# A change to a kernel

A Trainium2 kernel in raw Bass. Each change is traced through the code before it is run; then its result is given, and at the end why.

## The inputs

From the reference program:

~~~python
kernel_name = 'mk_conv_seq_d1_conv_nhwc128_r4_9134ee'
~~~

The reference program's inputs, by name, type and shape:

~~~text
x: float32 [8, 16, 128, 32]
L0_conv_g1: float32 [32]
L0_conv_b1: float32 [32]
L0_conv_qkv_w: float32 [32, 96]
L0_conv_qkv_b: float32 [96]
L0_conv_rpb: float32 [441, 4]
L0_conv_proj_w: float32 [32, 32]
L0_conv_proj_b: float32 [32]
L0_conv_g2: float32 [32]
L0_conv_b2: float32 [32]
L0_conv_fc1_w: float32 [32, 128]
L0_conv_fc1_b: float32 [128]
L0_conv_fc2_w: float32 [128, 32]
L0_conv_fc2_b: float32 [32]
~~~

## The kernel

This version passes the check below. Parts that the changes do not touch are left out, as marked.

~~~python
from contextlib import ExitStack
import concourse.bass as bass
from concourse import mybir
B, H, W, C = 8, 16, 128, 32
HEADS, HD = 4, 8
WH, WW, SHIFT = 4, 32, 2
TOK = WH * WW
GW = W // WW
NG = H // WH
WPI = GW * NG
NWIN = B * WPI
NGRP = B * NG
F = 4 * C
HTOK = HEADS * TOK
IMG = WPI * C
SCALE = HD ** -0.5
EPS = 1e-5
NPART = 3
SLOT_PARTS = ((0, 0, 0, 1, 1, 2), (0, 1, 2, 0, 1, 0))
NSLOT = len(SLOT_PARTS[0])
KROWS = HD * NSLOT
MROWS = 2
HALF = WPI // 2 * TOK
_WIDTHS = dict(g1=1, b1=1, g2=1, b2=1, qkb=1, qks=1, fc1b=1, fc2b=1, colscale=128, wqk=256, wv=128,
               ident=128, flip=128, vb=128, wp=128, sel=HEADS * HD + HEADS, pb=C, mask=3 * 128, w1=GW * F, w2=C)
PCOL, _at = {}, 0
for _n, _w in _WIDTHS.items():
    PCOL[_n] = (_at, _at + _w)
    _at += _w
NPCOL = _at
ONES_BF16 = 1 + 0x3F80 / 2 ** 23
LEAD = 8
EXP_LAG, AV_LAG = 3, 4
HEAD_STEPS = 8
POOL_WINDOWS = (1, 3, 5, 7, 9, 13, 15)
NPROB = 8
LOOPS = 3
BODY = 2 * WPI
TAIL_STEPS = 8
def swin_kernel(nc, x, params, rel1, rel2, scratch, out):
    fp32, bf16 = mybir.dt.float32, mybir.dt.bfloat16
    ALU, ACT, AX = mybir.AluOpType, mybir.ActivationFunctionType, mybir.AxisListType
    with ExitStack() as ctx:
        def sb(name, shape, dt=fp32):
            return ctx.enter_context(nc.sbuf_tensor(name, shape, dt))
        def sem(name):
            return ctx.enter_context(nc.semaphore(name))
        X = sb("X", [128, NWIN * C])
        par = sb("par", [128, NPCOL])
        def P(name):
            a, b = PCOL[name]
            return par[:, a:b]
# ... lines 53 to 58 left out
        w1 = sb("w1_s", [128, GW * F])
# ... lines 60 to 62 left out
        f_bias = sb("f_bias", [128, 1])
        neghalf = sb("neghalf", [128, WPI])
        q_rows = sb("q_rows", [128, 2, HEADS * WPI * TOK], bf16)
        k_rows = sb("k_rows", [128, 2, HEADS * WPI * TOK], bf16)
        parts = sb("parts", [128, 2, NPART, 2 * 512], bf16)
# ... lines 68 to 76 left out
        yT = sb("yT", [128, 2, 512])
# ... lines 78 to 80 left out
        m_mid = sb("m_mid", [HEADS * GW, 2, 128], bf16)
        prob = sb("prob", [128, NPROB, HTOK])
        oT = sb("oT", [128, 2, 512])
        rec = sb("rec", [128, GW * HEADS])
        onorm = sb("onorm", [128, 128])
        onT = sb("onT", [128, 128])
        hT = prob
        mT2 = sb("mT2", [128, 512])
        res = sb("res", [128, 2, IMG])
        def bank(name):
            return ctx.enter_context(nc.psum_tensor(name, [128, 512], fp32))
        ps1 = [bank("ps1a"), bank("ps1b")]
        ps2 = [bank("ps2a"), bank("ps2b")]
        pav = bank("pav")
        pch = bank("pch")
        pst = [bank("pst0"), bank("pst1")]
        d_x0, d_x1, d_xr, d_par, d_rel = sem("d_x0"), sem("d_x1"), sem("d_xr"), sem("d_par"), sem("d_rel")
        d_scr, d_mrow, d_out = sem("d_scr"), sem("d_mrow"), [sem("d_out0"), sem("d_out1")]
        d_qk = [sem("d_qk0"), sem("d_qk1")]
        w_ready, b_ps, b_ready, rel_ready, zero_ready = (sem("w_ready"), sem("b_ps"), sem("b_ready"),
                                                         sem("rel_ready"), sem("zero_ready"))
        credits_ready, rel_ps, ident_ready = sem("credits_ready"), sem("rel_ps"), sem("ident_ready")
        sum_done, mean_done, xc_done, sq_done, var_done = (sem("sum_done"), sem("mean_done"), sem("xc_done"),
                                                           sem("sq_done"), sem("var_done"))
        veps_done, rstd_done, yn_done, xpb_done = sem("veps_done"), sem("rstd_done"), sem("yn_done"), sem("xpb_done")
        yTp_done, yT_done, qk_done, hi_done, rest_done = (sem("yTp_done"), sem("yT_done"), sem("qk_done"),
                                                          sem("hi_done"), sem("rest_done"))
        mid_done, lo_done, vp_done, va_done = sem("mid_done"), sem("lo_done"), sem("vp_done"), sem("va_done")
        s1_done, max_done = sem("s1_done"), sem("max_done")
        mT_done, mhi_done, mmid_done = sem("mT_done"), sem("mhi_done"), sem("mmid_done")
        s2_done, dve_biased = sem("s2_done"), sem("dve_biased")
        s2_copied, pool_biased = sem("s2_copied"), sem("pool_biased")
        exp_done, av_done = sem("exp_done"), sem("av_done")
        oT_done, otok_done, rec_done, on_done = sem("oT_done"), sem("otok_done"), sem("rec_done"), sem("on_done")
        onTp_done, onT_done, proj_done, x2_done = (sem("onTp_done"), sem("onT_done"), sem("proj_done"),
                                                   sem("x2_done"))
        fc1_done, gelu_done = sem("fc1_done"), sem("gelu_done")
        fc2_done, mT2_done, mlp_done, res_done = sem("fc2_done"), sem("mT2_done"), sem("mlp_done"), sem("res_done")
        CREDIT = {max_done: 2, av_done: 4, s2_done: 2 * WPI, mT_done: 2,
                  d_scr: 2 * 96, d_mrow: 2 * 32, d_qk[0]: 2 * 32, d_qk[1]: 2 * 32, lo_done: 2,
                  rest_done: 2, va_done: 2, oT_done: 1, otok_done: 2, x2_done: 1, yTp_done: 2, vp_done: 2,
                  gelu_done: 4, fc2_done: 2, mT2_done: 1, res_done: 1, mlp_done: 1,
                  d_out[0]: 16, d_out[1]: 16}
        def after(eng, s, count):
            if isinstance(count, int) and count <= 0:
                return
            eng.wait_ge(s, count + CREDIT.get(s, 0))
        def after_all(eng, *waits):
            values = [c + CREDIT.get(s, 0) for s, c in waits]
            values = [v if isinstance(v, int) else eng.to_reg(v) for v in values]
            for (s, c), v in zip(waits, values):
                if not isinstance(c, int) or c > 0:
                    eng.wait_ge(s, v)
        block = ctx.enter_context(nc.Block())
        def live(it, index, n):
            return not isinstance(it, int) or 0 <= index < n
        def staged(it, j, at, n):
            b = (j - at) // WPI + 2
            return [b] if (j - at) % WPI == 0 and b >= 2 and live(it, b, n) else []
        def drive(eng, step):
            for j in range(HEAD_STEPS):
                step(0, j)
            with eng.Fori(0, LOOPS) as it:
                for j in range(HEAD_STEPS, HEAD_STEPS + BODY):
                    step(it, j)
            for j in range(HEAD_STEPS + LOOPS * BODY, NWIN + TAIL_STEPS):
                step(0, j)
        def drive_images(eng, image):
            image(0, 0)
            with eng.Fori(0, 2) as it:
                image(it, 1)
                image(it, 2)
            for b in range(5, B + 1):
                image(0, b)
        def norm_cols(it, n):
            return img_cols(it, n % B)
        def img_cols(it, b):
            return bass.ds(it * (2 * IMG) + b * IMG, IMG)
        def win_col(jw):
            g, wx = (jw // GW) % NG, jw % GW
            return wx * NG * TOK + g * TOK
        def max_bank(k):
            return pst[(1, 1, 0, 0)[k % NG]]
        def by_pool(jw):
            return jw % WPI in POOL_WINDOWS
        def path_count(it, jw):
            same = [w for w in range(WPI) if (w in POOL_WINDOWS) == by_pool(jw)]
            return it * (2 * len(same)) + jw // WPI * len(same) + sum(w <= jw % WPI for w in same)
        def kind(jw):
            return 2 * ((jw // GW) % NG == NG - 1) + (jw % GW == GW - 1)
        @block.sync
        def _(sp):
            sp.dma_start(X[:, 0:IMG], x[:, 0:IMG]).then_inc(d_x0, 16)
            sp.dma_start(X[:, IMG:2 * IMG], x[:, IMG:2 * IMG]).then_inc(d_x1, 16)
            sp.dma_start(par[:, 0:PCOL["wp"][0]], params[:, 0:PCOL["wp"][0]]).then_inc(d_par, 16)
            sp.dma_start(par[:, PCOL["wp"][0]:], params[:, PCOL["wp"][0]:]).then_inc(d_par, 16)
            for t, src in enumerate((rel1, rel2)):
                for y in range(WH):
                    runs = bass.AP(src.tensor, (y * HEADS * WH) * (2 * WW - 1),
                                   [[1, WW], [2 * WW - 1, HEADS * WH], [1, WW]])
                    sp.dma_start(prob[WW * y:WW * (y + 1), t, :].rearrange("p (a c) -> p a c", c=WW),
                                 runs).then_inc(d_rel, 16)
            sp.dma_start(X[:, 2 * IMG:], x[:, 2 * IMG:]).then_inc(d_xr, 16)
            sp.wait_ge(credits_ready, 1)
            def scatter_parts(it, b):
                after_all(sp, (d_qk[0], it * 64 + 32 * (b - 1)), (d_qk[1], it * 64 + 32 * (b - 1)))
                for part, done in enumerate((hi_done, mid_done, lo_done)):
                    after(sp, done, it * 4 + 2 * (b + 1))
                    for qk in range(2):
                        rows = slice(64 * qk, 64 * qk + 64)
                        a, z = ((0, 3), (3, 5), (5, 6))[part if qk == 0 else NPART - 1 - part]
                        if qk:
                            src = parts[rows, b % 2, 0:z - a, :]
                        else:
                            src = parts[rows, b % 2, part:part + 1, :].to_broadcast([64, z - a, 2 * 512])
                        dst = scratch[b % 2, qk, :, :, a:z, :].rearrange("w r s n -> (w r) s n")
                        sp.dma_start(dst, src).then_inc(d_scr, 16)
            def gather_rows(it, b):
                after_all(sp, (d_scr, it * 192 + 96 * (b + 1)),
                          (s2_done, it * 32 + 16 * (b - 1)))
                for w in range(2):
                    for qk, rows in enumerate((q_rows, k_rows)):
                        dst = rows[0:KROWS, b % 2, :].rearrange("p (h w n) -> p h w n", h=HEADS, w=2)[:, :, w, :]
                        src = scratch[b % 2, qk, w].rearrange("(h d) s n -> (d s) h n", h=HEADS)
                        sp.dma_start(dst, src).then_inc(d_qk[w], 16)
            scatter_parts(0, 0)
            sp.wait_ge(zero_ready, 3)
            gather_rows(0, 0)
            scatter_parts(0, 1)
            sp.wait_ge(zero_ready, 5)
            with sp.Fori(0, LOOPS) as it:
                for b in range(2):
                    gather_rows(it, b + 1)
                    scatter_parts(it, b + 2)
            gather_rows(0, 7)
            def store(it, b):
                after(sp, res_done, it * 2 + b + 1)
                sp.dma_start(out[:, bass.ds(it * (2 * IMG) + b * IMG, IMG)], res[:, b % 2, :]).then_inc(d_out[b], 16)
            with sp.Fori(0, B // 2) as it:
                for b in range(2):
                    store(it, b)
            for b in range(2):
                after(sp, d_out[b], 16 * (B // 2))
        @block.gpsimd
        def _(pool):
# ... lines 226 to 228 left out
            pool.sem_inc(credits_ready, 5)
            pool.memset(neghalf[:], -0.5).then_inc(zero_ready, 1)
            pool.wait_ge(zero_ready, 1)
            def fill_rows(b):
                pool.memset(k_rows[:, b, :].bitcast(fp32), ONES_BF16).then_inc(zero_ready, 1)
                pool.memset(q_rows[:, b, :].bitcast(fp32), 0.0).then_inc(zero_ready, 1)
            fill_rows(0)
            def center(it, n):
                xs = X[:, norm_cols(it, n)].rearrange("p (w c) -> p w c", c=C)
                pool.wait_ge(mean_done, it * 2 + n + 1)
                pool.tensor_tensor(xc[:, n % 2, :].rearrange("p (w c) -> p w c", c=C), xs,
                                   mean[:, n % 2, :].unsqueeze(2).to_broadcast([128, WPI, C]),
                                   ALU.subtract).then_inc(xc_done, 1)
            def scale(it, n):
                v = lambda t: t[:, n % 2, :].rearrange("p (w c) -> p w c", c=C)
                pool.wait_ge(veps_done, it * 2 + n + 1)
                pool.tensor_tensor(rstd[:, n % 2, :], var[:, n % 2, :], neghalf[:], ALU.pow).then_inc(rstd_done, 1)
                pool.wait_ge(rstd_done, it * 2 + n + 1)
                after(pool, yTp_done, it * 2 + n - 1)
                pool.tensor_tensor(v(yn), v(xc), rstd[:, n % 2, :].unsqueeze(2).to_broadcast([128, WPI, C]),
                                   ALU.mult).then_inc(yn_done, 1)
            def low_part(it, b, p):
                after(pool, mid_done, it * 4 + 2 * b + p + 1)
                pool.tensor_tensor(parts[:, b % 2, 2, 512 * p:512 * (p + 1)], rest[:, p, :],
                                   parts[:, b % 2, 1, 512 * p:512 * (p + 1)], ALU.subtract).then_inc(lo_done, 1)
            def add_proj_bias(it, b):
                xs = X[:, img_cols(it, b)].rearrange("p (w c) -> p w c", c=C)
                pool.tensor_tensor(xs, xs, P("pb").unsqueeze(1).to_broadcast([128, WPI, C]),
                                   ALU.add).then_inc(xpb_done, 1)
            def bias_scores(it, j):
                pool.wait_ge(s2_copied, path_count(it, j))
                pool.tensor_tensor(prob[:, j % NPROB, :], prob[:, j % NPROB, :], rel_j[:, kind(j), :],
                                   ALU.add).then_inc(pool_biased, 1)
            pool.wait_ge(d_par, 32)
            pool.wait_ge(zero_ready, 3)
            center(0, 0)
            center(0, 1)
# ... lines 266 to 268 left out
            for p in range(2):
                low_part(0, 0, p)
            pool.wait_ge(lo_done, 2 + CREDIT[lo_done])
            fill_rows(1)
            pool.wait_ge(zero_ready, 5)
            for p in range(2):
                low_part(0, 1, p)
            pool.wait_ge(d_xr, 16)
            pool.wait_ge(rel_ready, 8)
            def step(it, j):
                b, w = j // WPI, j % WPI
                if by_pool(j) and live(it, j, NWIN):
                    bias_scores(it, j)
                if w == 3 and live(it, b + 1, B):
                    add_proj_bias(it, b + 1)
                for n in staged(it, j, 8, B + 2):
                    center(it, n)
                for n in staged(it, j, 10, B + 2):
                    scale(it, n)
                for p in range(2):
                    for n in staged(it, j, 16 + p, B):
                        low_part(it, n, p)
            drive(pool, step)
            center(0, B + 2)
            def image(it, b):
                if live(it, b + 2, B):
                    scale(it, B + b + 2)
                if live(it, b + 3, B):
                    center(it, B + b + 3)
            drive_images(pool, image)
        @block.vector
        def _(dve):
            def means(it, n):
                if n >= B:
                    after(dve, x2_done, it * 8 + NG * (n - B + 1))
                dve.tensor_reduce(ssum[:, n % 2, :], X[:, norm_cols(it, n)].rearrange("p (w c) -> p w c", c=C),
                                  AX.X, ALU.add).then_inc(sum_done, 1)
                dve.wait_ge(sum_done, it * 2 + n + 1)
                dve.tensor_scalar(mean[:, n % 2, :], ssum[:, n % 2, :], 1.0 / C, None, ALU.mult).then_inc(mean_done, 1)
            def variances(it, n):
                dve.wait_ge(sq_done, it * 2 + n + 1)
                dve.tensor_reduce(vsum[:, n % 2, :], sq[:, n % 2, :].rearrange("p (w c) -> p w c", c=C), AX.X,
                                  ALU.add).then_inc(var_done, 1)
                dve.wait_ge(var_done, it * 2 + n + 1)
                dve.tensor_scalar(var[:, n % 2, :], vsum[:, n % 2, :], 1.0 / C, EPS, ALU.mult,
                                  ALU.add).then_inc(veps_done, 1)
# ... lines 315 to 322 left out
            dve.tensor_tensor(wqk_c[:].rearrange("p (a n) -> p a n", a=2), P("wqk").rearrange("p (a n) -> p a n", a=2),
                              P("colscale").unsqueeze(1).to_broadcast([128, 2, 128]), ALU.mult).then_inc(w_ready, 1)
            dve.tensor_copy(b1wide[:], P("b1").to_broadcast([128, 128])).then_inc(w_ready, 1)
            dve.tensor_scalar(wv[:], P("wv"), P("g1"), None, ALU.mult).then_inc(w_ready, 1)
            dve.wait_ge(w_ready, 5)
            dve.tensor_scalar(wqk[:], wqk_c[:], P("g1"), None, ALU.mult).then_inc(w_ready, 1)
            dve.tensor_scalar(w1[:], P("w1"), P("g2"), None, ALU.mult).then_inc(w_ready, 1)
            dve.wait_ge(b_ps, 1)
            dve.scalar_tensor_tensor(qk_bias[:], P("qkb"), P("qks"), pst[0][:, 0:1], ALU.mult,
                                     ALU.add).then_inc(b_ready, 1)
            dve.tensor_tensor(v_bias[:], pst[0][:, 128:256], P("vb"), ALU.add).then_inc(b_ready, 1)
            dve.tensor_tensor(f_bias[:], pst[0][:, 256:257], P("fc1b"), ALU.add).then_inc(b_ready, 1)
            def remainder(it, b, p):
                after(dve, lo_done, it * 4 + 2 * (b - 1) + p + 1)
                dve.wait_ge(hi_done, it * 4 + 2 * b + p + 1)
                dve.scalar_tensor_tensor(rest[:, p, :], pst[1 - p][:], qk_bias[:],
                                         parts[:, b % 2, 0, 512 * p:512 * (p + 1)], ALU.add,
                                         ALU.subtract).then_inc(rest_done, 1)
            def values(it, b):
                dve.wait_ge(vp_done, it * 2 + b + 1 + CREDIT[vp_done])
                after(dve, av_done, it * 32 + 16 * (b - 1))
                dve.tensor_tensor(
                    va[:, b % 2, :].rearrange("p (g n c) -> p g n c", g=NG, c=32)[:, :, :, 0:HD],
                    pst[1][:].rearrange("p (g n c) -> p g n c", g=NG, c=HD),
                    v_bias[:].rearrange("p (n c) -> p n c", c=HD).unsqueeze(1).to_broadcast([128, NG, GW * HEADS, HD]),
                    ALU.add).then_inc(va_done, 1)
            def row_max(it, j):
                if j % GW == 0:
                    after(dve, mT_done, it * 8 + j // GW - 1)
                dve.wait_ge(s1_done, it * 32 + j + 1)
                dve.tensor_reduce(negm[:, (j // GW) % 2, :].rearrange("p (h w) -> p h w", h=HEADS)[:, :, j % GW],
                                  ps1[j % 2][:].rearrange("p (h n) -> p h n", h=HEADS), AX.X, ALU.max,
                                  negate=True).then_inc(max_done, 1)
            def max_parts(it, k):
                after(dve, mT_done, it * 8 + k + 1)
                after(dve, d_mrow, it * 256 + 32 * (k - 1))
                t = max_bank(k)[0:HEADS * GW, 0:128]
                dve.tensor_copy(m_hi[:, k % 2, :], t).then_inc(mhi_done, 1)
                dve.wait_ge(mhi_done, it * 8 + k + 1)
                dve.tensor_tensor(m_mid[:, k % 2, :], t, m_hi[:, k % 2, :], ALU.subtract).then_inc(mmid_done, 1)
            variances(0, 0)
            variances(0, 1)
            for p in range(2):
                remainder(0, 0, p)
            for t, dst in enumerate((rel_i, rel_j)):
                dve.wait_ge(rel_ps, t + 1)
                dve.tensor_copy(dst[:, 0, :], ps2[t][:]).then_inc(rel_ready, 1)
                for m in range(3):
                    a = PCOL["mask"][0] + 128 * m
# ... lines 372 to 385 left out
            def step(it, j):
                b, w, k, i = j // WPI, j % WPI, j // GW, j % GW
                for n in staged(it, j, 8, B + 2):
                    means(it, n)
                for n in staged(it, j, 10, B + 2):
                    variances(it, n)
                if live(it, j + LEAD, NWIN):
                    row_max(it, j + LEAD)
                if i == 0 and live(it, k + 1, NGRP):
                    max_parts(it, k + 1)
                if not by_pool(j) and live(it, j, NWIN):
                    dve.wait_ge(s2_done, it * 32 + j + 1 + CREDIT[s2_done])
                    after(dve, av_done, it * 32 + j - NPROB + 1)
                    dve.tensor_tensor(prob[:, j % NPROB, :], ps2[j % 2][:], rel_j[:, kind(j), :],
                                      ALU.add).then_inc(dve_biased, 1)
                if w == 4 and live(it, b + 1, B):
                    values(it, b + 1)
                for p in range(2):
                    for n in staged(it, j, 15 + p, B):
                        remainder(it, n, p)
                if i == 1 and live(it, k - 2, NGRP):
                    after(dve, otok_done, it * 8 + k - 1)
                    o = pch[:, 0:256].rearrange("p (w n) -> p w n", w=GW)
                    dve.reciprocal(rec[:].rearrange("p (w h) -> p w h", w=GW),
                                   o[:, :, HEADS * HD:HEADS * HD + HEADS]).then_inc(rec_done, 1)
                    dve.wait_ge(rec_done, it * 8 + k - 1)
                    dve.tensor_tensor(onorm[:].rearrange("p (w h d) -> p w h d", w=GW, h=HEADS),
                                      o[:, :, 0:HEADS * HD].rearrange("p w (h d) -> p w h d", h=HEADS),
                                      rec[:].rearrange("p (w h) -> p w h", w=GW).unsqueeze(3)
                                      .to_broadcast([128, GW, HEADS, HD]), ALU.mult).then_inc(on_done, 1)
                if i == 3 and live(it, k - 2, NGRP):
                    dve.wait_ge(proj_done, it * 8 + k - 1)
                    dve.wait_ge(xpb_done, it * 2 + (k - 2) // NG + 1)
                    xs = X[:, bass.ds(it * (2 * IMG) + (k - 2) * GW * C, GW * C)]
                    dve.tensor_tensor(xs, xs, pch[:, 0:128], ALU.add).then_inc(x2_done, 1)
            drive(dve, step)
            def mlp_out(it, b):
                after(dve, fc2_done, it * 2 + b + 1)
                after(dve, mlp_done, it * 2 + b)
                dve.tensor_scalar(mT2[:], pav[:], P("fc2b"), None, ALU.add).then_inc(mT2_done, 1)
            def add_residual(it, b):
                dve.wait_ge(mlp_done, it * 2 + b + 1 + CREDIT[mlp_done])
                after(dve, d_out[b % 2], it * 16 + 16 * (b // 2))
                dve.tensor_tensor(res[:, b % 2, :], pch[:], X[:, img_cols(it, b)], ALU.add).then_inc(res_done, 1)
            means(0, B + 2)
            def image(it, b):
                if live(it, b - 1, B):
                    mlp_out(it, b - 1)
                if live(it, b + 2, B):
                    variances(it, B + b + 2)
                if live(it, b + 3, B):
                    means(it, B + b + 3)
                if live(it, b - 1, B):
                    add_residual(it, b - 1)
            drive_images(dve, image)
        @block.scalar
        def _(act):
            act.wait_ge(credits_ready, 2)
            def copy_yT(it, b):
                act.wait_ge(yTp_done, it * 2 + b + 1 + CREDIT[yTp_done])
                if b < B + 2:
                    after(act, vp_done, it * 2 + b - 1)
                else:
                    act.wait_ge(fc1_done, it * 8 + 4 * (b - B - 1))
                act.activation(yT[:, b % 2, :], pst[0][:], ACT.Copy).then_inc(yT_done, 1)
            def high_part(it, b, p):
                act.wait_ge(qk_done, it * 4 + 2 * b + p + 1)
                after(act, d_scr, it * 192 + 96 * (b - 1))
                act.activation(parts[:, b % 2, 0, 512 * p:512 * (p + 1)], pst[1 - p][:], ACT.Identity,
                               bias=qk_bias[:]).then_inc(hi_done, 1)
            def middle_part(it, b, p):
                act.wait_ge(rest_done, it * 4 + 2 * b + p + 1 + CREDIT[rest_done])
                act.activation(parts[:, b % 2, 1, 512 * p:512 * (p + 1)], rest[:, p, :],
                               ACT.Copy).then_inc(mid_done, 1)
            def square(it, n):
                act.wait_ge(xc_done, it * 2 + n + 1)
                act.activation(sq[:, n % 2, :], xc[:, n % 2, :], ACT.Square).then_inc(sq_done, 1)
            def copy_s2(it, j):
                act.wait_ge(s2_done, it * 32 + j + 1 + CREDIT[s2_done])
                after(act, av_done, it * 32 + j - NPROB + 1)
                act.activation(prob[:, j % NPROB, :], ps2[j % 2][:], ACT.Copy).then_inc(s2_copied, 1)
            def exponential(it, j):
                act.wait_ge(pool_biased if by_pool(j) else dve_biased, path_count(it, j))
                act.activation(prob[:, j % NPROB, :], prob[:, j % NPROB, :], ACT.Exp).then_inc(exp_done, 1)
            def send_max(it, k):
                act.wait_ge(mmid_done, it * 8 + k + 1)
                g = k % NG
                for r, t in enumerate((m_hi, m_mid)):
                    dst = q_rows[KROWS + r:KROWS + r + 1, (k // NG) % 2, :] \
                        .rearrange("p (a g n) -> p a g n", g=NG, n=TOK)[:, :, g, :]
                    act.dma_start(dst, t[:, k % 2, :]).then_inc(d_mrow, 16)
            act.wait_ge(d_par, 32)
            act.activation(ident_b[:], P("ident"), ACT.Copy).then_inc(ident_ready, 1)
            square(0, 0)
            square(0, 1)
            act.wait_ge(b_ready, 3)
            for b in range(2):
                copy_yT(0, b)
                for p in range(2):
                    high_part(0, b, p)
                for p in range(2):
                    middle_part(0, b, p)
            send_max(0, 0)
            def step(it, j):
                b, w, k, i = j // WPI, j % WPI, j // GW, j % GW
                for n in staged(it, j, 9, B + 2):
                    square(it, n)
                if i == 0 and live(it, k - 2, NGRP):
                    act.wait_ge(av_done, it * 32 + GW * (k - 1) + CREDIT[av_done])
                    after(act, otok_done, it * 8 + k - 3)
                    act.activation(oT[:, k % 2, :], pav[:], ACT.Copy).then_inc(oT_done, 1)
                if i == 3 and live(it, k - 2, NGRP):
                    act.wait_ge(onTp_done, it * 8 + k - 1)
                    act.activation(onT[:], pch[:, 0:128], ACT.Copy).then_inc(onT_done, 1)
                if live(it, j - EXP_LAG, NWIN):
                    exponential(it, j - EXP_LAG)
                if by_pool(j) and live(it, j, NWIN):
                    copy_s2(it, j)
                if i == 1 and live(it, k + 1, NGRP):
                    send_max(it, k + 1)
                for n in staged(it, j, 13, B + 2):
                    copy_yT(it, n)
                for p in range(2):
                    for n in staged(it, j, 14 + p, B):
                        high_part(it, n, p)
                    for n in staged(it, j, 16 + p, B):
                        middle_part(it, n, p)
            drive(act, step)
            def gelu(it, b, w):
                act.wait_ge(fc1_done, it * 8 + 4 * b + w + 1)
                after(act, fc2_done, it * 2 + b - 1)
                act.activation(hT[:, 4 * (b % 2) + w, :], (ps1 + ps2)[w][:], ACT.Gelu,
                               bias=f_bias[:]).then_inc(gelu_done, 1)
            square(0, B + 2)
            def image(it, b):
                if live(it, b, B):
                    gelu(it, b, 0)
                    gelu(it, b, 1)
                if b + 1 >= 2 and live(it, b + 1, B):
                    copy_yT(it, B + b + 1)
                if live(it, b, B):
                    gelu(it, b, 2)
                    gelu(it, b, 3)
                if live(it, b + 3, B):
                    square(it, B + b + 3)
            drive_images(act, image)
        @block.tensor
        def _(pe):
            pe.wait_ge(credits_ready, 3)
            pe.wait_ge(w_ready, 5)
            pe.matmul(pst[0][:, 0:1], wqk_c[:, 0:128], P("b1"), start=True, stop=True)
            pe.matmul(pst[0][:, 128:256], b1wide[:], P("wv"), start=True, stop=True)
            pe.matmul(pst[0][:, 256:257], P("w1")[:, 0:128], P("b2"), start=True, stop=True).then_inc(b_ps, 1)
            def transpose_y(it, b):
                if b < B:
                    after(pe, rest_done, it * 4 + 2 * b)
                else:
                    after(pe, rest_done, 2 * B)
                    pe.wait_ge(yT_done, it * 2 + b)
                pe.wait_ge(yn_done, it * 2 + b + 1)
                for g in range(NG):
                    mm = pe.transpose(pst[0][:, 128 * g:128 * (g + 1)], yn[:, b % 2, 128 * g:128 * (g + 1)], P("ident"))
                mm.then_inc(yTp_done, 1)
            def project_qk(it, b, p, values):
                if p == 0:
                    after(pe, va_done, values)
                    after(pe, rest_done, it * 4 + 2 * b - 1)
                pe.wait_ge(yT_done, it * 2 + b + 1)
                pe.matmul(pst[1 - p][:], wqk[:, 128 * p:128 * (p + 1)], yT[:, b % 2, :], start=True,
                          stop=True).then_inc(qk_done, 1)
            def project_v(it, b, halves):
                after(pe, rest_done, halves)
                for g in range(NG):
                    mm = pe.matmul(pst[1][:, 128 * g:128 * (g + 1)], yT[:, b % 2, 128 * g:128 * (g + 1)], wv[:],
                                   start=True, stop=True)
                mm.then_inc(vp_done, 1)
            def s1(it, j):
                if (j // GW) % NG == 0 and j % 2 == 0:
                    w = (j % GW) // 2
                    after(pe, d_qk[w], it * 64 + 32 * (j // WPI + 1))
                after(pe, max_done, it * 32 + j - 1)
                c = win_col(j)
                pe.matmul(ps1[j % 2][:], ident_b[:], rel_i[:, kind(j), :], start=True, stop=False)
                for h in range(HEADS):
                    a = HALF * 2 * h + c
                    mm = pe.matmul(ps1[j % 2][:, 128 * h:128 * (h + 1)],
                                   q_rows[0:KROWS, (j // WPI) % 2, a:a + TOK],
                                   k_rows[0:KROWS, (j // WPI) % 2, a:a + TOK], start=False, stop=h == HEADS - 1)
                mm.then_inc(s1_done, 1)
            def s2(it, j):
                if j % GW == 0:
                    after(pe, d_mrow, it * 256 + 32 * (j // GW + 1))
                if j >= 2:
                    pe.wait_ge(s2_copied if by_pool(j - 2) else dve_biased, path_count(it, j - 2))
                c = win_col(j)
                for h in range(HEADS):
                    a = HALF * 2 * h + c
                    mm = pe.matmul(ps2[j % 2][:, 128 * h:128 * (h + 1)],
                                   k_rows[:, (j // WPI) % 2, a:a + TOK],
                                   q_rows[:, (j // WPI) % 2, a:a + TOK], start=True, stop=True)
                mm.then_inc(s2_done, 1)
            def av(it, j):
                k, i = j // GW, j % GW
                if i == 0:
                    after(pe, oT_done, it * 8 + k)
                    if (k % NG) == 0:
                        after(pe, va_done, it * 2 + k // NG + 1)
                after(pe, exp_done, it * 32 + j + 1)
                for h in range(HEADS):
                    a = ((j % WPI) * HEADS + h) * 32
                    mm = pe.matmul(pav[32 * h:32 * (h + 1), 128 * i:128 * (i + 1)],
                                   va[:, (j // WPI) % 2, a:a + 32], prob[:, j % NPROB, 128 * h:128 * (h + 1)],
                                   start=True, stop=True)
                mm.then_inc(av_done, 1)
            def wait_counts(s, count, total):
                pe.wait_ge(s, (min(count, total) if isinstance(count, int) else count) + CREDIT.get(s, 0))
            def transpose_max(it, k):
                b = (k - 1) // NG
                after(pe, mmid_done, it * 8 + k)
                if k % NG == 0:
                    after(pe, va_done, min(b + 2, B) if isinstance(it, int) else it * 2 + b + 2)
                elif k % NG == 1:
                    wait_counts(rest_done, it * 4 + 2 * (b + 1) + 1, 2 * B)
                elif k % NG == 2:
                    wait_counts(rest_done, it * 4 + 2 * (b + 1) + 2, 2 * B)
                    pe.wait_ge(yT_done, it * 2 + b + 2)
                pe.wait_ge(max_done, it * 32 + GW * (k + 1) + CREDIT[max_done])
                pe.transpose(max_bank(k)[0:HEADS * GW, 0:128], negm[:, k % 2, :], P("ident")).then_inc(mT_done, 1)
            pe.wait_ge(w_ready, 6)
# ... lines 615 to 617 left out
            for t in range(2):
                pe.matmul(ps2[t][:], P("flip"), prob[:, t, :], start=True, stop=True).then_inc(rel_ps, 1)
            for b in range(2):
                transpose_y(0, b)
# ... lines 622 to 624 left out
            pe.wait_ge(rel_ready, 4)
            pe.wait_ge(ident_ready, 1)
            for j in range(LEAD):
                s1(0, j)
                if j == 5:
                    transpose_max(0, 0)
            def step(it, j):
                b, w, k, i = j // WPI, j % WPI, j // GW, j % GW
                if live(it, j + LEAD, NWIN):
                    s1(it, j + LEAD)
                if w == 4 and live(it, b + 1, B):
                    pe.wait_ge(mmid_done, it * 8 + k + 1)
                    project_v(it, b + 1, it * 4 + 2 * b + 4)
                if i == 0 and live(it, k + 1, NGRP):
                    transpose_max(it, k + 1)
                if live(it, j, NWIN):
                    s2(it, j)
                if live(it, j - AV_LAG, NWIN):
                    av(it, j - AV_LAG)
                for n in staged(it, j, 13, B + 2):
                    pe.wait_ge(mmid_done, it * 8 + k + 1)
                    transpose_y(it, n)
                for p in range(2):
                    for n in staged(it, j, 14 + p, B):
                        pe.wait_ge(mmid_done, it * 8 + k + 2)
                        project_qk(it, n, p, it * 2 + n)
                if i == 1 and live(it, k - 2, NGRP):
                    after(pe, oT_done, it * 8 + k - 1)
                    after(pe, x2_done, it * 8 + k - 2)
                    for u in range(GW):
                        mm = pe.matmul(pch[:, 64 * u:64 * u + HEADS * HD + HEADS],
                                       oT[:, k % 2, 128 * u:128 * (u + 1)], P("sel"), start=True, stop=True)
                    mm.then_inc(otok_done, 1)
                if i == 2 and live(it, k - 2, NGRP):
                    pe.wait_ge(on_done, it * 8 + k - 1)
                    pe.transpose(pch[:, 0:128], onorm[:], P("ident")).then_inc(onTp_done, 1)
                if i == 3 and live(it, k - 2, NGRP):
                    pe.wait_ge(onT_done, it * 8 + k - 1)
                    pe.matmul(pch[:, 0:128], onT[:], P("wp"), start=True, stop=True).then_inc(proj_done, 1)
            drive(pe, step)
            after(pe, x2_done, NGRP)
            def fc1(it, b, w):
                if w == 0:
                    pe.wait_ge(yT_done, it * 2 + B + b + 1)
                after(pe, gelu_done, it * 8 + 4 * (b - 1) + w + 1)
                pe.matmul((ps1 + ps2)[w][:], w1[:, F * w:F * (w + 1)], yT[:, b % 2, :], start=True,
                          stop=True).then_inc(fc1_done, 1)
            def fc2(it, b):
                after(pe, gelu_done, it * 8 + 4 * (b + 1))
                after(pe, mT2_done, it * 2 + b)
                for w in range(GW):
                    mm = pe.matmul(pav[32 * w:32 * (w + 1), :], P("w2"), hT[:, 4 * (b % 2) + w, :], start=True,
                                   stop=True)
                mm.then_inc(fc2_done, 1)
            def transpose_out(it, b):
                after(pe, mT2_done, it * 2 + b + 1)
                after(pe, res_done, it * 2 + b)
                for g in range(NG):
                    mm = pe.transpose(pch[:, 128 * g:128 * (g + 1)], mT2[:, 128 * g:128 * (g + 1)], P("ident"))
                mm.then_inc(mlp_done, 1)
            def image(it, b):
                if live(it, b, B):
                    fc1(it, b, 0)
                    fc1(it, b, 1)
                if live(it, b - 1, B):
                    fc2(it, b - 1)
                if b + 1 >= 2 and live(it, b + 1, B):
                    transpose_y(it, B + b + 1)
                if live(it, b, B):
                    fc1(it, b, 2)
                if live(it, b - 1, B):
                    transpose_out(it, b - 1)
                if live(it, b, B):
                    fc1(it, b, 3)
            drive_images(pe, image)
def _to_tokens(x):
    import numpy as np
    x = np.roll(x, (-SHIFT, -SHIFT), axis=(1, 2))
    x = x.reshape(B, NG, WH, GW, WW, C).transpose(2, 4, 0, 1, 3, 5)
    return np.ascontiguousarray(x.reshape(TOK, NWIN * C))
def _from_tokens(y):
    import numpy as np
    y = y.reshape(WH, WW, B, NG, GW, C).transpose(2, 3, 0, 4, 1, 5).reshape(B, H, W, C)
    return np.ascontiguousarray(np.roll(y, (SHIFT, SHIFT), axis=(1, 2)))
def _masks():
    import numpy as np
    y, x = np.divmod(np.arange(TOK), WW)
    below, right = (y >= WH - SHIFT).astype(int), (x >= WW - SHIFT).astype(int)
    return [np.where(r[:, None] != r[None, :], -100.0, 0.0).astype(np.float32)
            for r in (right, below, 2 * below + right)]
def _pack(p):
    import numpy as np
    a = np.zeros((128, NPCOL), np.float32)
    def put(name, v):
        lo, hi = PCOL[name]
        a[:, lo:hi] = v
    for n, k in (("g1", "g1"), ("b1", "b1"), ("g2", "g2"), ("b2", "b2"), ("fc2b", "fc2_b")):
        put(n, np.tile(p[k], GW)[:, None])
    put("fc1b", p["fc1_b"][:, None])
    put("qkb", np.concatenate([np.tile(p["qkv_b"][C * qk:C * (qk + 1)], 2) for qk in range(2)])[:, None])
    scale = np.repeat([SCALE, 1.0], 2 * C).astype(np.float32)
    put("qks", scale[:, None])
    put("colscale", scale[None, :])
    put("vb", np.tile(p["qkv_b"][2 * C:], GW)[None, :])
# ... lines 729 to 734 left out
    w1, sel = (a[:, PCOL[n][0]:PCOL[n][1]] for n in ("w1", "sel"))
    for w in range(GW):
        rows = slice(C * w, C * (w + 1))
        half, half_w = w % 2, w // 2
        for qk in range(2):
# ... lines 740 to 749 left out
def _runs(rpb):
    import numpy as np
    t = rpb.T.reshape(HEADS, 2 * WH - 1, 2 * WW - 1)
    return [np.ascontiguousarray(np.stack([s[:, WH - 1 - y:2 * WH - 1 - y, :] for y in range(WH)]))
            for s in (t[:, ::-1, ::-1], t)]
def kernel(**inputs):
# ... lines 756 to 762 left out
    ins = [nc.dram_tensor(k, v.shape, mybir.dt.float32, kind="ExternalInput").ap() for k, v in arrays.items()]
    scratch = nc.dram_tensor("slots", (2, 2, 2, C, NSLOT, HALF), mybir.dt.bfloat16, kind="Internal").ap()
    out = nc.dram_tensor("y_tok", (TOK, NWIN * C), mybir.dt.float32, kind="ExternalOutput").ap()
# ... lines 766 to 769 left out
~~~

## The check

Each version is built for the chip and then run in the instruction-level simulator with its race detector on. The run must end, and the outputs must be finite and agree with the reference within bounds. A version can fail by a data race, a semaphore race, a deadlock, NaN or inf, wrong values, a read of memory that it has not written, or a refusal by the build. The simulator fills memory that was never written with NaN and refuses most reads of bytes that still belong to an earlier tile.

## Change 1, to the kernel above

~~~diff
--- before.py
+++ after.py
@@ -16,7 +16,7 @@
 SCALE = HD ** -0.5
 EPS = 1e-5
 NPART = 3
-SLOT_PARTS = ((0, 0, 0, 1, 1, 2), (0, 1, 2, 0, 1, 0))
+SLOT_PARTS = ((0, 0, 0, 1, 2, 1), (2, 1, 0, 0, 0, 1))
 NSLOT = len(SLOT_PARTS[0])
 KROWS = HD * NSLOT
 MROWS = 2
@@ -84,7 +84,7 @@
         rec = sb("rec", [128, GW * HEADS])
         onorm = sb("onorm", [128, 128])
         onT = sb("onT", [128, 128])
-        hT = prob
+        hT = k_rows[:, 0, :].bitcast(fp32).rearrange("p (w n) -> p w n", n=512)
         mT2 = sb("mT2", [128, 512])
         res = sb("res", [128, 2, IMG])
         def bank(name):
@@ -146,7 +146,6 @@
             for j in range(HEAD_STEPS + LOOPS * BODY, NWIN + TAIL_STEPS):
                 step(0, j)
         def drive_images(eng, image):
-            image(0, 0)
             with eng.Fori(0, 2) as it:
                 image(it, 1)
                 image(it, 2)
@@ -162,8 +161,10 @@
         def max_bank(k):
             return pst[(1, 1, 0, 0)[k % NG]]
         def by_pool(jw):
-            return jw % WPI in POOL_WINDOWS
+            return jw % WPI in POOL_WINDOWS and jw < NWIN - LEAD
         def path_count(it, jw):
+            if isinstance(it, int):
+                return sum(by_pool(v) == by_pool(jw) for v in range(jw + 1))
             same = [w for w in range(WPI) if (w in POOL_WINDOWS) == by_pool(jw)]
             return it * (2 * len(same)) + jw // WPI * len(same) + sum(w <= jw % WPI for w in same)
         def kind(jw):
@@ -188,12 +189,11 @@
                     after(sp, done, it * 4 + 2 * (b + 1))
                     for qk in range(2):
                         rows = slice(64 * qk, 64 * qk + 64)
-                        a, z = ((0, 3), (3, 5), (5, 6))[part if qk == 0 else NPART - 1 - part]
-                        if qk:
-                            src = parts[rows, b % 2, 0:z - a, :]
-                        else:
-                            src = parts[rows, b % 2, part:part + 1, :].to_broadcast([64, z - a, 2 * 512])
-                        dst = scratch[b % 2, qk, :, :, a:z, :].rearrange("w r s n -> (w r) s n")
+                        slots = [i for i, own in enumerate(SLOT_PARTS[qk]) if own == part]
+                        every = slots[1] - slots[0] if len(slots) > 1 else 1
+                        src = parts[rows, b % 2, part:part + 1, :].to_broadcast([64, len(slots), 2 * 512])
+                        dst = scratch[b % 2, qk, :, :, slots[0]:slots[-1] + 1:every, :] \
+                            .rearrange("w r s n -> (w r) s n")
                         sp.dma_start(dst, src).then_inc(d_scr, 16)
             def gather_rows(it, b):
                 after_all(sp, (d_scr, it * 192 + 96 * (b + 1)),
@@ -236,6 +236,8 @@
             def center(it, n):
                 xs = X[:, norm_cols(it, n)].rearrange("p (w c) -> p w c", c=C)
                 pool.wait_ge(mean_done, it * 2 + n + 1)
+                if n >= 2:
+                    pool.wait_ge(yn_done, it * 2 + n - 1)
                 pool.tensor_tensor(xc[:, n % 2, :].rearrange("p (w c) -> p w c", c=C), xs,
                                    mean[:, n % 2, :].unsqueeze(2).to_broadcast([128, WPI, C]),
                                    ALU.subtract).then_inc(xc_done, 1)
@@ -288,13 +290,18 @@
                 for p in range(2):
                     for n in staged(it, j, 16 + p, B):
                         low_part(it, n, p)
+                if j == NWIN - 2:
+                    center(0, B + 2)
+                if j == NWIN:
+                    center(0, B + 3)
+                if j == NWIN + 1:
+                    scale(0, B + 2)
             drive(pool, step)
-            center(0, B + 2)
             def image(it, b):
+                if live(it, b + 3, B):
+                    center(it, B + b + 3)
                 if live(it, b + 2, B):
                     scale(it, B + b + 2)
-                if live(it, b + 3, B):
-                    center(it, B + b + 3)
             drive_images(pool, image)
         @block.vector
         def _(dve):
@@ -403,6 +410,11 @@
                 for p in range(2):
                     for n in staged(it, j, 15 + p, B):
                         remainder(it, n, p)
+                if j == NWIN - 2:
+                    means(0, B + 2)
+                if j == NWIN:
+                    variances(0, B + 2)
+                    means(0, B + 3)
                 if i == 1 and live(it, k - 2, NGRP):
                     after(dve, otok_done, it * 8 + k - 1)
                     o = pch[:, 0:256].rearrange("p (w n) -> p w n", w=GW)
@@ -427,16 +439,13 @@
                 dve.wait_ge(mlp_done, it * 2 + b + 1 + CREDIT[mlp_done])
                 after(dve, d_out[b % 2], it * 16 + 16 * (b // 2))
                 dve.tensor_tensor(res[:, b % 2, :], pch[:], X[:, img_cols(it, b)], ALU.add).then_inc(res_done, 1)
-            means(0, B + 2)
             def image(it, b):
-                if live(it, b - 1, B):
-                    mlp_out(it, b - 1)
+                if live(it, b + 3, B):
+                    means(it, B + b + 3)
+                mlp_out(it, b - 1)
                 if live(it, b + 2, B):
                     variances(it, B + b + 2)
-                if live(it, b + 3, B):
-                    means(it, B + b + 3)
-                if live(it, b - 1, B):
-                    add_residual(it, b - 1)
+                add_residual(it, b - 1)
             drive_images(dve, image)
         @block.scalar
         def _(act):
@@ -486,6 +495,11 @@
                 for p in range(2):
                     middle_part(0, b, p)
             send_max(0, 0)
+            def gelu(it, b, w):
+                act.wait_ge(fc1_done, it * 8 + 4 * b + w + 1)
+                after(act, fc2_done, it * 2 + b - 1)
+                act.activation(hT[:, 4 * (b % 2) + w, :], (ps1 + ps2)[w][:], ACT.Gelu,
+                               bias=f_bias[:]).then_inc(gelu_done, 1)
             def step(it, j):
                 b, w, k, i = j // WPI, j % WPI, j // GW, j % GW
                 for n in staged(it, j, 9, B + 2):
@@ -503,31 +517,31 @@
                     copy_s2(it, j)
                 if i == 1 and live(it, k + 1, NGRP):
                     send_max(it, k + 1)
-                for n in staged(it, j, 13, B + 2):
+                for n in staged(it, j, 13, B + 1):
                     copy_yT(it, n)
+                if j == NWIN:
+                    copy_yT(0, B + 1)
                 for p in range(2):
                     for n in staged(it, j, 14 + p, B):
                         high_part(it, n, p)
                     for n in staged(it, j, 16 + p, B):
                         middle_part(it, n, p)
+                if j in (NWIN - 1, NWIN + 1):
+                    square(0, B + 2 + (j > NWIN))
+                if j >= NWIN + EXP_LAG and j < NWIN + EXP_LAG + GW:
+                    gelu(0, 0, j - NWIN - EXP_LAG)
             drive(act, step)
-            def gelu(it, b, w):
-                act.wait_ge(fc1_done, it * 8 + 4 * b + w + 1)
-                after(act, fc2_done, it * 2 + b - 1)
-                act.activation(hT[:, 4 * (b % 2) + w, :], (ps1 + ps2)[w][:], ACT.Gelu,
-                               bias=f_bias[:]).then_inc(gelu_done, 1)
-            square(0, B + 2)
             def image(it, b):
                 if live(it, b, B):
                     gelu(it, b, 0)
                     gelu(it, b, 1)
-                if b + 1 >= 2 and live(it, b + 1, B):
+                if live(it, b + 1, B):
                     copy_yT(it, B + b + 1)
+                if live(it, b + 3, B):
+                    square(it, B + b + 3)
                 if live(it, b, B):
                     gelu(it, b, 2)
                     gelu(it, b, 3)
-                if live(it, b + 3, B):
-                    square(it, B + b + 3)
             drive_images(act, image)
         @block.tensor
         def _(pe):
@@ -628,6 +642,17 @@
                 s1(0, j)
                 if j == 5:
                     transpose_max(0, 0)
+            def fc1(it, b, w):
+                if w == 0:
+                    pe.wait_ge(yT_done, it * 2 + B + b + 1)
+                if isinstance(it, int) and b == 0:
+                    if w < 2:
+                        after(pe, max_done, NWIN)
+                    else:
+                        pe.wait_ge(s2_copied if by_pool(NWIN - 4 + w) else dve_biased, path_count(0, NWIN - 4 + w))
+                after(pe, gelu_done, it * 8 + 4 * (b - 1) + w + 1)
+                pe.matmul((ps1 + ps2)[w][:], w1[:, F * w:F * (w + 1)], yT[:, b % 2, :], start=True,
+                          stop=True).then_inc(fc1_done, 1)
             def step(it, j):
                 b, w, k, i = j // WPI, j % WPI, j // GW, j % GW
                 if live(it, j + LEAD, NWIN):
@@ -641,9 +666,11 @@
                     s2(it, j)
                 if live(it, j - AV_LAG, NWIN):
                     av(it, j - AV_LAG)
-                for n in staged(it, j, 13, B + 2):
+                for n in staged(it, j, 13, B + 1):
                     pe.wait_ge(mmid_done, it * 8 + k + 1)
                     transpose_y(it, n)
+                if j == NWIN:
+                    transpose_y(0, B + 1)
                 for p in range(2):
                     for n in staged(it, j, 14 + p, B):
                         pe.wait_ge(mmid_done, it * 8 + k + 2)
@@ -661,14 +688,12 @@
                 if i == 3 and live(it, k - 2, NGRP):
                     pe.wait_ge(onT_done, it * 8 + k - 1)
                     pe.matmul(pch[:, 0:128], onT[:], P("wp"), start=True, stop=True).then_inc(proj_done, 1)
+                if j in (NWIN - 2, NWIN - 1):
+                    fc1(0, 0, j - NWIN + 2)
+                if j in (NWIN + 1, NWIN + 2):
+                    fc1(0, 0, j - NWIN + 1)
             drive(pe, step)
             after(pe, x2_done, NGRP)
-            def fc1(it, b, w):
-                if w == 0:
-                    pe.wait_ge(yT_done, it * 2 + B + b + 1)
-                after(pe, gelu_done, it * 8 + 4 * (b - 1) + w + 1)
-                pe.matmul((ps1 + ps2)[w][:], w1[:, F * w:F * (w + 1)], yT[:, b % 2, :], start=True,
-                          stop=True).then_inc(fc1_done, 1)
             def fc2(it, b):
                 after(pe, gelu_done, it * 8 + 4 * (b + 1))
                 after(pe, mT2_done, it * 2 + b)
@@ -686,14 +711,12 @@
                 if live(it, b, B):
                     fc1(it, b, 0)
                     fc1(it, b, 1)
-                if live(it, b - 1, B):
-                    fc2(it, b - 1)
-                if b + 1 >= 2 and live(it, b + 1, B):
+                fc2(it, b - 1)
+                if live(it, b + 1, B):
                     transpose_y(it, B + b + 1)
                 if live(it, b, B):
                     fc1(it, b, 2)
-                if live(it, b - 1, B):
-                    transpose_out(it, b - 1)
+                transpose_out(it, b - 1)
                 if live(it, b, B):
                     fc1(it, b, 3)
             drive_images(pe, image)
~~~

### Trace

1. The hunks, in order.
- `SLOT_PARTS` and `scatter_parts`: new slot order in `scratch`, with broadcast sources and stepped slot slices; `d_scr`.
- `hT` becomes an fp32 view of `k_rows[:, 0, :]` instead of `prob`.
- `drive_images` loses `image(0, 0)`.
- `by_pool` is false for `jw >= 120`; `path_count` gains an int branch (`s2_copied`, `pool_biased`, `dve_biased`).
- Pool: `center` waits on `yn_done`; center(10), center(11) and scale(10) move to steps 126, 128 and 129; `image` is reordered.
- DVE: means(10) at step 126, variances(10) and means(11) at step 128; `image` is reordered.
- ACT: copy_yT(9) at 128, square(10) at 127, square(11) at 129, gelu(0, w) at 131 to 134.
- PE: `fc1` gains waits; transpose_y(9) at 128; fc1(0, w) at 126, 127, 129 and 130 (`ps1`, `ps2`).

Constants: NWIN = 128, NGRP = 32, B = 8. The loop covers j = 8 to 103 and the tail j = 104 to 135 with `it` = 0.

2. Slots. The pairs (q part, k part) are (0,2), (0,1), (0,0), (1,0), (2,0), (1,1): the same six products as before. For q the slices are 0:3:1, 3:6:2 and 4:5. For k they are 2:5:1, 1:6:4 and 0:1. Each slot is written once, and six DMAs still give 96 on `d_scr`. Each DMA now reads only the part whose `done` it has just awaited. `_pack` and `kernel` are partly left out.

3. `path_count`. At j = 9, the old formula gives 5 (windows 1, 3, 5, 7, 9), and so does the new sum. Inside the loop `jw` is at most 39, so `by_pool` is unchanged there. In the tail, 121, 125 and 127 move to the DVE path on all four engines alike. dve(127) = 128 − (49 + 4) = 75, and DVE makes 75 increments. The counts agree.

4. `hT`. One half of `k_rows` holds 8192 bf16 = 4096 fp32 = 8 × 512, so index `4 * (b % 2) + w` stays within 0 to 7. Could gelu overwrite keys still needed? Half 0 was last read by s1 and s2 of image 6 (j ≤ 111). gelu(0, 0) waits for `fc1_done` ≥ 1, a matmul issued at step 126. The Trainium skill, "PSUM — Partial Sum Buffer", states that matmuls start and complete in program order, so those reads are done. The last gather into half 0 was awaited by `s1` through `d_qk`. `fc2` reads only after `gelu_done`. This alias holds.

5. Early `fc1`. w = 0 at step 126 waits for `yT_done` ≥ 9, which copy_yT(8) gives at ACT step 109, and for `max_done` ≥ 128 + 2, the last `row_max` (step 119). That frees `ps1`. w = 2 writes `ps2[0]` after `dve_biased` ≥ path_count(126); w = 3 writes `ps2[1]` after path_count(127). Both name the last readers. The `gelu_done` count is ≤ 0 and is skipped. On ACT, exponential(127) is at step 130 and the gelus follow from 131.

6. transpose_y(9) at step 128 writes `pst[0]` without the `mmid_done` wait. The last user of that bank is `max_parts(31)` (`max_bank` index 0). s2(124) waited for `d_mrow` ≥ 32·32, which follows `send_max(31)` and its `mmid_done` ≥ 32. The order survives. `yT_done` ≥ 9 and `yn_done` ≥ 10 are given earlier, by copy_yT(8) at ACT step 109 and scale(9) at step 122.

7. Moved norm stages.
- means(10) waits for `x2_done` ≥ 12; 29 have been issued.
- means(10) overwrites `mean[:, 0]`, read by center(8). DVE's variances(8) waited for square(8), which follows center(8).
- means(11) overwrites `mean[:, 1]`, and variances(9) covers center(9) the same way.
- center(11) waits for `yn_done` ≥ 10. It overwrites `xc[:, 1]`, also read by square(9), which scale(9) implies through `veps_done`.
- square(11) writes `sq[:, 1]`, read by variances(9), and `xc_done` ≥ 12 implies it.
- scale(10) waits for `yTp_done` ≥ 9 and `veps_done` ≥ 11, given at DVE step 128.
No cycle forms: square(10) at ACT step 127 needs only center(10) and means(10).

8. Reordered images, trip b = 1. DVE runs means(12), mlp_out(0), variances(11), add_residual(0). Pool runs center(12), then scale(11). ACT runs gelu(1,0), gelu(1,1), copy_yT(10), square(12), gelu(1,2), gelu(1,3).

Is `mean[:, 0]` free for means(12)? variances(10) implies center(10), so yes. At b = 2, means(13) writes `mean[:, 1]` after variances(11), which implies center(11). center(12) waits for `yn_done` ≥ 11, scale(10). square(12) writes `sq[:, 0]`, and its chain runs through scale(10) to `veps_done` ≥ 11, after variances(10) has read. variances(12) overwrites `var[:, 0]` after square(12), center(12) and scale(10). At b = 4, means(15) is the last; b = 5 gives variances(15) and scale(15). The counts reach 16.

9. PE at b = 1: fc1(1, 0) waits for `yT_done` ≥ 10, given by copy_yT(9) at step 128. It also waits for `gelu_done` ≥ 1, and fc2(0) waits for ≥ 4. copy_yT(10) waits for `fc1_done` ≥ 4 before it overwrites `yT[:, 0]`. copy_yT(9) takes the `vp_done` branch: 8 + 2, all eight `project_v`. transpose_y(10) needs scale(10), done in the tail. scale(11) waits for `yTp_done` ≥ 10. No wait points backwards.

10. What did the removed `image(0, 0)` carry? Its `gelu_done` credit waits went, and step 5 covers them. fc2(0) writes `pav` after PE's otok matmul waited for `oT_done` ≥ 32. transpose_out(0) writes `pch` after `x2_done` ≥ 32.

The old order put mlp_out before means. Does means(12) directly follow a conflicting DVE instruction? At b = 1 it follows the `x2_done` add into `X` at step 139's place; by the `live` test the last such add is k − 2 = 31 at step 135. That add writes image 7, while means(12) reads image 4 and waits for `x2_done` ≥ 20. At b = 4, means(15) waits for ≥ 32. Later trips follow add_residual, which only reads `X`. means(11) at step 128 writes `ssum[:, 1]`, last read by the scalar op of means(9), whose `mean_done` reaches DVE through center(9) and `sq_done` ≥ 10.

11. The new wait in `center` inside the main loop: n = 2 at step 8 needs `yn_done` ≥ 1, from the prologue (lines 266 to 268 are left out). In steady state scale(n − 2) precedes it on the same queue, so the value is always reachable.

12. Weighing. Every moved read and write found a covering wait, direct or by chain, and no cycle appeared. The riskiest new access is gelu writing `hT` over `k_rows[:, 0, :]` in the attention tail, closed by `act.wait_ge(fc1_done, it * 8 + 4 * b + w + 1)` together with matmul completion order. Next are fc1's writes to `ps2`, closed by the `dve_biased` wait, and the stepped slot DMAs, which name each element once. The forecast is a pass.

Verdict before the run: it passes the check (chance of passing: 70 in 100).

### Result

The version failed with a semaphore race.

~~~text
SemaphoreRace: Activation (I-1944) increments semaphore 106:d_mrow from 1056 to 1072 and is not ordered after PE (I-3580)'s wait for it >= 1056, which can be met by Activation (I-1923) (incremented it to 1040), Activation (I-1924) (incremented it to 1056) and also by Activation (I-1924) (incremented it to 1056) and this update: on hardware the wait may pass after either.
~~~

## Trying a fix

Activation's update 1056 to 1072 is the first DMA of `send_max(31)`: credit 64 plus 31 groups of 32 is 1056. PE's wait for 1056 is `s2(120)`'s `d_mrow` wait, counting groups 0 to 30. Formerly `copy_s2(121)` ran on ACT before `send_max(31)`; its `s2_done` wait ordered that send after `s2(120)`. The new `jw < NWIN - LEAD` in `by_pool` makes window 121 a DVE window, so ACT skips it. `mmid_done` does not help: `transpose_max(31)` precedes `s2(120)` on PE. A repair can put the send after the PE wait. Waiting on `s2_done` in ACT's step does so and keeps the new split. Every earlier send has i == 1 in a Pool window, so only this one loses its order.

~~~diff
--- before.py
+++ after.py
@@ -517,4 +517,6 @@
                     copy_s2(it, j)
                 if i == 1 and live(it, k + 1, NGRP):
+                    if not by_pool(j):
+                        act.wait_ge(s2_done, it * 32 + j + 1 + CREDIT[s2_done])
                     send_max(it, k + 1)
                 for n in staged(it, j, 13, B + 1):
~~~

The added wait asks for 122 + 32, the count that `copy_s2(121)` used to await, so both `send_max(31)` increments follow the PE wait. It brings no cycle: `s2(121)` needs `copy_s2(119)` and the matmuls before it need exponentials up to 117, all earlier on ACT. No increment count or buffer changes. The remaining risk is a second fault in the moved norm and MLP stages that this race hid; their waits look covered. Chance of passing: 85 in 100.

The patched version passed the check.

The run confirms that ordering `send_max(31)` behind PE's wait removes the race; the patched version was not run on a chip. The patch cures the fault and keeps the new split, but ACT now awaits `s2(121)`, where `s2(120)` would do. "Every earlier send" is false for `send_max(0)`, which precedes every step. "Exponentials up to 117" is too far: `av(116)` is the last before `s2(121)`.

## Why change 1 failed

For a wait for at least a count, an increment that it did not count but that could fill the count is safe only when ordered after the wait or after the increments counted. The Trainium skill, "DMA: Bandwidth & Descriptors", gives the reason: a later DMA in flight on a shared semaphore can fill the count. Before the change the first condition held, because 1, 5, 9 and 13 are all in `POOL_WINDOWS`. After the change the second did not hold either: `max_parts(31)` awaits `d_mrow` only up to the sends of group 29 (1024 with the credit), so nothing orders `send_max(31)` after the completion of `send_max(30)`.

On a chip, `s2(120)` could likewise start early and read stale maximum rows of `q_rows`; the effect on the output is not run.

The trace in hindsight. Step 3 stopped too soon: "In the tail, 121, 125 and 127 move to the DVE path on all four engines alike … The counts agree." These sentences and the count of 75 are right. The step assumed that a change of path alters only counts. Listing what still orders `send_max(31)` after PE's `d_mrow` wait would have shown nothing later on PE than `transpose_max(31)`, which is issued just before that wait.

Step 10 looked for removed waits in `image(0, 0)` only. Its "`gelu_done` credit waits went" is false: at b = 0 the count is w − 3, at most 0, so `after` never emitted them. Step 6 used `d_mrow` as proof of order ("s2(124) waited for `d_mrow` ≥ 32·32", 1088 with the credit) and never examined the wait at j = 120. "Step 139's place" in step 10 is false: the tail ends at 135. The trace named no second fault, and the run of the patched version showed none.

To carry over. When a changed predicate drops an instruction from an engine's step, list the waits that go with it and see which later instructions on that engine relied on them. For a DMA on a semaphore shared by successive batches, check that its issue still follows either the consumer's wait for the previous batch or the completion of that batch's own DMAs.
